# A change to a kernel

A Trainium2 kernel in raw Bass. Each change is traced through the code before it is run; then its result is given, and at the end why.

## The inputs

From the reference program:

~~~python
kernel_name = 'mk_adaln_attn_ffn_d2_seqx_r8_2f8465'
~~~

The reference program's inputs, by name, type and shape:

~~~text
x: float32 [16, 128, 128]
itok_B_0_7: int32 [16]
fside_Bx2_0: float32 [16, 2]
condB_angle: float32 [16]
condB_zX: float32 [16]
condB_zY: float32 [16]
condB_zR: float32 [16]
itok_B_0_2: int32 [16]
L0_cond_weight: float32 [8, 128, 128]
L0_cond_bias: float32 [8, 128]
L0_attn_W_key: float32 [16, 128, 64]
L0_attn_W_query: float32 [16, 128, 64]
L0_attn_W_values: float32 [16, 128, 64]
L0_attn_W_output: float32 [16, 64, 128]
L0_attn_Bias_key: float32 [16, 64]
L0_attn_Bias_query: float32 [16, 64]
L0_attn_Bias_values: float32 [16, 64]
L0_attn_Bias_output: float32 [128]
L0_ffn_Wqkv: float32 [6, 128, 3072]
L0_ffn_q_scale: float32 [6, 64]
L0_ffn_k_scale: float32 [6, 64]
L0_ffn_Wo: float32 [6, 1024, 128]
L0_ffn_ln_g: float32 [6, 128]
L0_ffn_ln_b: float32 [6, 128]
L0_ffn_W1: float32 [6, 128, 682]
L0_ffn_b1: float32 [6, 682]
L0_ffn_W2: float32 [6, 341, 128]
L0_ffn_b2: float32 [6, 128]
L1_attn_Wq: float32 [128, 128]
L1_attn_Wk: float32 [128, 128]
L1_attn_Wv: float32 [128, 256]
L1_attn_Wg: float32 [128, 256]
L1_attn_Wgk1: float32 [128, 16]
L1_attn_Wgk2: float32 [16, 128]
L1_attn_bgk2: float32 [128]
L1_attn_Wo: float32 [256, 128]
L1_attn_rms_w: float32 [64]
L1_cond2_expert_wi: float32 [4, 128, 512]
L1_cond2_expert_wo: float32 [4, 512, 128]
L1_cond2_share_wi: float32 [3, 128, 512]
L1_cond2_share_wo: float32 [3, 512, 128]
L1_cond2_gate_vecs: float32 [3, 4]
L1_cond2_gate_w1: float32 [512, 128]
L1_cond2_gate_w2: float32 [128, 4]
L1_ffn_Wg: float32 [128, 8]
L1_ffn_bg: float32 [8]
L1_ffn_W1: float32 [8, 128, 128]
L1_ffn_b1: float32 [8, 128]
L1_ffn_W2: float32 [8, 128, 128]
L1_ffn_b2: float32 [8, 128]
~~~

## The kernel

This version passes the check below. Parts that the changes do not touch are left out, as marked.

~~~python
from contextlib import ExitStack
import numpy as np
import concourse.bass as bass
from concourse import mybir
F32 = mybir.dt.float32
BF16 = mybir.dt.bfloat16
I32 = mybir.dt.int32
ALU = mybir.AluOpType
ACT = mybir.ActivationFunctionType
AX = mybir.AxisListType
B = 16
P = 128
N = B * P
HALF = P // 2
CH = 4
CW = CH * P
NCH = B // CH
HEADS, HD = 16, 64
# ... lines 19 to 23 left out
DEPTH = 6
LOCAL = DEPTH * TICKS
WINDOW = 32
INNER = int(P * 4 * 2 / 3)
FCH = [(0, P), (P, P), (2 * P, INNER - 2 * P)]
SUBJ = 8
# ... lines 30 to 33 left out
SIDE, WIN = 16, 32
TILES = P // SIDE
QUADS = P // WIN
RG_STEPS = TILES // 2
# ... lines 38 to 48 left out
PI_BELOW = 3.1415925
GLH, GLK, GLV, RANK = 4, 32, 64, 16
# ... lines 51 to 58 stand in the diff
FFN_FIRST, FFN_EVERY = TICKS // NCH + L_PROJ, TICKS // NCH
F_SHIFT, F_MEAN, F_SQUARE, F_VAR, F_SPREAD, F_GATE, F_GELU, F_UP, F_DOWN = 0, 1, 2, 3, 5, 6, 10, 11, 14
SLOTS = LOCAL + L_PROJ + FFN_EVERY + 2
LOAD_UP, LOAD_DOWN = 17, 20
SLOT_V = ((0, 1), (0, 0), (1, 1))
BAND = 2 * WINDOW
# ... lines 65 to 85 left out
class Semaphores:
    def __init__(self, sem):
# ... lines 88 to 96 left out
        self.consts_set = sem("consts_set")
# ... lines 98 to 106 left out
        self.out_ready = sem("out_ready")
        self.out_stored = sem("out_stored")
        self.out_turned = sem("out_turned")
# ... lines 110 to 132 left out
        self.rg_consts = sem("rg_consts")
# ... lines 134 to 162 left out
        self.g_added = sem("g_added")
        self.g_steps = sem("g_steps")
# ... lines 165 to 173 left out
        self.g_rms = sem("g_rms")
        self.g_sg = sem("g_sg")
# ... lines 176 to 196 stand in the diff
        self.m_hot = sem("m_hot")
        self.m_up = sem("m_up")
        self.m_masked = sem("m_masked")
        self.m_y = sem("m_y")
# ... lines 201 to 203 left out
        self.m_gelu = sem("m_gelu")
        self.m_added = sem("m_added")
# ... lines 206 to 234 left out
        self.added = sem("attn_added")
def build(nc, d, out):
    with ExitStack() as ctx:
        def sb(name, shape, dt=F32):
            return ctx.enter_context(nc.sbuf_tensor(name, shape, dt))
        def sem(name):
            return ctx.enter_context(nc.semaphore(name))
        bank = [ctx.enter_context(nc.psum_tensor(f"bank{i}", [P, 512], F32)) for i in range(6)]
        scores = ctx.enter_context(nc.psum_tensor("scores", [P, 2, 512], F32))
        qk_ps = bank[0:2]
# ... lines 245 to 253 left out
        XT = sb("XT", [P, N])
        ZT = sb("ZT", [P, N])
        ident = sb("ident", [P, P])
# ... lines 257 to 262 left out
        ones = sb("ones", [P, P])
# ... lines 264 to 281 left out
        sq = [sb(f"sq{i}", [P, 512]) for i in range(2)]
# ... lines 283 to 286 left out
        qn = [qn_pair[:, i, :] for i in range(2)]
# ... lines 288 to 290 left out
        t2 = [t2_pair[:, i, :] for i in range(2)]
        qr_pair = sb("qr_pair", [P, 2, 512])
        qr = [qr_pair[:, i, :] for i in range(2)]
        qkT = [sb(f"qkT{i}", [P, 512]) for i in range(2)]
# ... lines 295 to 301 left out
        on = [sb(f"on{i}", [P, GV]) for i in range(2)]
# ... lines 303 to 308 left out
        step = sb("step", [P, 3, B])
# ... lines 310 to 325 left out
        xf = [sb(f"xf{i}", [P, CW]) for i in range(2)]
# ... lines 327 to 333 left out
        mask_wide, pick_wide = t1[0][:, 0:BAND], oT[1][0:ME, 0:ME * P]
# ... lines 335 to 352 left out
        e_up_w = sb("e_up_w", [P, 4 * F])
        e_spare = rg_win[:, :, :, :].rearrange("p b g w -> p (b g w)")
        e_down_w, e_sel = e_spare[:, 0:4 * F], (e_spare[:, 4 * F:8 * F], e_spare[:, 8 * F:12 * F])
# ... lines 356 to 362 left out
        rg_line = e_up_w[:, 0:4 * B * TILES]
        rg_centre = e_up_w[:, 512:512 + 2 * B * RG_GROUPS].rearrange("p (i n) -> p i n", i=2)
# ... lines 365 to 388 stand in the diff
            return e_down_w[:, e * F:(e + 1) * F].rearrange("p (j e) -> p j e", j=FJ) if e < 4 \
                else share_down[:, e - 4, :, :]
# ... lines 391 to 395 left out
        def over(ap, shape, axis):
            return ap.unsqueeze(axis).to_broadcast(shape)
# ... lines 398 to 400 left out
        def _(sp):
# ... lines 402 to 455 left out
            def load_up(up):
                sp.dma_start(w1[:, :], up).then_inc(s.wffn_loaded, 16)
            def load_down(dn):
                sp.dma_start(w2[:, 0:2, :], dn[0:2 * P, :].rearrange("(j p) e -> p j e", p=P))\
# ... lines 460 to 466 stand in the diff
            sp.wait_ge(s.rg_params, 64)
            for b in range(B):
                sp.wait_ge(a.added, b + 1)
# ... lines 470 to 487 left out
            sp.dma_start(share_down[:, :, :, :],
                         d["L1_cond2_share_wo"].rearrange("e (j p) f -> p e j f", p=P)).then_inc(s.e_loaded, 16)
            sp.dma_start(gw1[:, :, :], d["L1_cond2_gate_w1"].rearrange("(k p) f -> p k f", p=P))\
                .then_inc(s.e_loaded, 16)
            sp.dma_start(gw2[:, :], d["L1_cond2_gate_w2"]).then_inc(s.e_loaded, 16)
            sp.dma_start(typew[:, :], d["L1_cond2_gate_vecs"].rearrange("t e -> (t e)").partition_broadcast(P))\
# ... lines 494 to 500 stand in the diff
            for t in range(LOCAL + 32):
# ... lines 502 to 534 left out
                if l and l < DEPTH and t % TICKS == LOAD_DOWN:
                    sp.wait_ge(s.lf_y, l * NCH)
                    load_down(d["L0_ffn_W2"][l])
            sp.wait_ge(a.y_ready, B + LOCAL)
            sp.dma_start(m_w1[:, :].rearrange("p (e i) -> p e i", e=ME), d["L1_ffn_W1"].rearrange("e p i -> p e i"))\
# ... lines 540 to 549 stand in the diff
        def ends(kind, u):
# ... lines 551 to 935 left out
        def ffn_step(u):
            c, step = divmod(u - FFN_FIRST, FFN_EVERY)
            return (c, step) if 0 <= c < DEPTH * NCH else (None, None)
        def ffn_last(u):
            c, step = divmod(u - FFN_FIRST - F_DOWN - 2, FFN_EVERY)
# ... lines 941 to 946 stand in the diff
                pe.wait_ge(a.pT_moved, TICKS + t)
                pe.wait_ge(a.v_moved, TICKS + min(u - 1 - L_V, LOCAL - 1) + 1)
                for r in range(2):
                    mm = pe.transpose(pTl_ps[:, r * P:(r + 1) * P], pr[t % 2][:, r * P:(r + 1) * P], ident[:, :])
# ... lines 951 to 1057 left out
            def down(c, j):
                l, w = c // NCH, FCH[j][1]
                if j == 0:
                    pe.wait_ge(s.lf_gated, 3 * c + 3)
                    pe.wait_ge(s.wffn_loaded, l * 48 + 48)
                mm = pe.matmul(ffn_ps[:, :], w2[0:w, j, :], hg[j][0:w, :], start=(j == 0), stop=(j == 2))
                if j == 2:
                    mm.then_inc(s.lf_y, 1)
# ... lines 1066 to 1087 left out
        def dve_local(dve):
            def tables(l):
# ... lines 1090 to 1094 left out
                for f in range(2):
                    mine, other = slice(f * HD // 2, (f + 1) * HD // 2), slice((1 - f) * HD // 2, (2 - f) * HD // 2)
# ... lines 1097 to 1137 left out
            def state(c):
                l, at = c // NCH, slice(c % NCH * CW, (c % NCH + 1) * CW)
# ... lines 1140 to 1146 stand in the diff
                if live(t) and bursts(u - 1):
                    dve.wait_ge(a.v_ready, TICKS + t + 1)
# ... lines 1149 to 1168 left out
                if live(t) and t % GROUPS == GROUPS - 1:
                    b = t // GROUPS
                    dve.wait_ge(a.y_ready, B + t + 1)
                    at = slice(b % B * P, (b % B + 1) * P)
# ... lines 1173 to 1204 left out
                if live(t):
# ... lines 1206 to 1208 left out
                    dve.tensor_reduce(ss[t % 2][:, :, 0], heads(sq[t % 2][:, :]), AX.X, ALU.add).then_inc(a.summed, 1)
                    if t >= 2:
                        dve.wait_ge(a.rs_ready, t - 1)
                    dve.wait_ge(a.summed, t + 1)
# ... lines 1213 to 1218 stand in the diff
                    if live(u - L_PROB):
                        dve.wait_ge(a.o_ready, TICKS + u - L_PROB + 1)
                    dve.wait_ge(a.exp_ready, TICKS + t - 1)
                    dve.tensor_reduce(negmax[t % 2][:, :].rearrange("p (r a) -> p r a", r=2),
                                      sl_ps.rearrange("p r (a k) -> p r a k", a=2), AX.X, ALU.max, negate=True)\
                        .then_inc(a.negmax_ready, 1)
        def act_local(act):
# ... lines 1226 to 1245 left out
            for u in range(SLOTS):
# ... lines 1247 to 1252 left out
                if live(t):
# ... lines 1254 to 1256 left out
                    for h in range(GH):
                        ex = act.activation(pr[t % 2][:, h * BAND:(h + 1) * BAND],
                                            sl_ps[:, h // 2, h % 2 * BAND:(h % 2 + 1) * BAND],
                                            ACT.Exp, bias=negmax[t % 2][:, h:h + 1],
                                            scale=1.0, accum_out=sums[t % 2][:, h:h + 1])
# ... lines 1262 to 1277 left out
                if live(t) and not bursts(u - 1):
                    act.wait_ge(a.pT_ready, TICKS + t + 1)
                    act.wait_ge(a.o_ready, TICKS + t - 1)
                    act.copy(pT[t % 2][:, 0:GB], pTl_ps).then_inc(a.pT_moved, 1)
                t = u - L_TURN
                if live(t) and not bursts(u):
# ... lines 1284 to 1289 stand in the diff
                        act.wait_ge(s.lf_state, (b - B) // CH + 1)
                    if b >= 2:
                        act.wait_ge(a.v_ready, TICKS + u - GROUPS)
                    shift(xs[b % 2], ZT[:, b % B * P:(b % B + 1) * P], s.xs_ready)
# ... lines 1294 to 1332 left out
        def gla_pe(pe, c):
            at = bass.ds(c * CW, CW)
# ... lines 1335 to 1392 left out
            def ordered(ins):
                step_no[0] += 1
                ins.then_inc(s.g_steps, 1)
                dve.wait_ge(s.g_steps, c * GLA_STEPS + step_no[0])
# ... lines 1397 to 1439 left out
            def masked(j):
                k = c * CH + j
                dve.wait_ge(s.g_a, k + 1)
                if j >= 2:
                    dve.wait_ge(s.g_o, k - 1)
                dve.tensor_tensor(ga[j % 2][:, :].rearrange("p (h c t) -> p h c t", h=GLH, c=2),
                                  scores[:, j % 2, :].rearrange("p (c h t) -> p h c t", h=GLH, c=2),
                                  over(gmask[:, :].rearrange("p (c t) -> p c t", c=2), [P, GLH, 2, HALF], 1),
                                  ALU.mult).then_inc(s.g_masked, 1)
# ... lines 1449 to 1471 left out
        def gla_act(act, c):
# ... lines 1473 to 1482 left out
            act.activation(seqs_of(ge[:, :])[:, :, 0:HALF], seqs_of(gn[:, :])[:, :, 0:HALF], ACT.Exp,
                           scale=1.0 / GATE_NORM).then_inc(s.g_exp, 1)
# ... lines 1485 to 1511 left out
        def gla_pool(pool, c):
            for j in range(CH):
# ... lines 1514 to 1705 stand in the diff
                              ALU.is_equal).then_inc(s.m_equal, 1)
            dve.wait_ge(s.m_equal, c + 1)
            ordered(dve.tensor_tensor(by_seq(m_logits[:, :]), by_seq(m_logits[:, :]), over(m_rank[:, :], [P, CH, ME], 1),
# ... lines 1709 to 1732 stand in the diff
            pe.wait_ge(s.const_loaded, 16 * 7)
            for c in range(NCH):
# ... lines 1735 to 1754 left out
            pe.wait_ge(s.rg_consts, 9)
            pe_local(pe)
            pe.wait_ge(s.lf_state, DEPTH * NCH)
            pe.wait_ge(s.x_final, NCH)
# ... lines 1759 to 1779 stand in the diff
            dve.memset(ones[:, :], 1.0).then_inc(s.rg_consts, 1)
            dve.memset(mean_w[:, :], 1.0 / P).then_inc(s.rg_consts, 1)
            dve.memset(xs[0][HALF:P, 0:1], 0.0).then_inc(s.rg_consts, 1)
            dve.memset(xs[1][HALF:P, 0:1], 0.0).then_inc(s.rg_consts, 1)
            for i in range(2):
                dve.memset(xf[i][HALF:P, :].rearrange("p (b t) -> p b t", b=CH)[:, :, 0:1], 0.0)\
                    .then_inc(s.rg_consts, 1)
            rigid_phase(dve)
# ... lines 1788 to 1794 stand in the diff
            for c in range(2):
                dve.wait_ge(s.cond_turned, c + 1)
                dve.tensor_copy(condT[:, 4 * c:4 * c + 4, 0:P], scores[:, c, :].rearrange("p (s o) -> p s o", s=4))\
# ... lines 1798 to 1810 left out
            for c in range(NCH):
                at = slice(c * CW, (c + 1) * CW)
                dve.wait_ge(s.lf_state, (DEPTH - 1) * NCH + c + 1)
                dve.tensor_tensor(XT[:, at], XT[:, at], ZT[:, at], ALU.add).then_inc(s.x_final, 1)
            dve.wait_ge(s.x_final, NCH)
# ... lines 1816 to 1836 stand in the diff
            act.dma_start(offset[:, :, :], d["fside_Bx2_0"].partition_broadcast(P)).then_inc(s.rg_params, 16)
# ... lines 1838 to 1843 left out
            act_local(act)
# ... lines 1845 to 1870 stand in the diff
    half = np.arange(0, HD, 2, dtype=np.float64)
    freqs = tok[:, None] / 10000.0 ** (half / HD)[None, :]
    scale = ((half + 0.4 * HD) / (1.4 * HD))[None, :] ** ((tok - P // 2) / (WINDOW // 2))[:, None]
    two = lambda t: np.concatenate([t, t], 1)
    qk = np.stack([8.0 * two(scale), 1.0 / two(scale)], 1)
# ... lines 1876 to 1920 left out
~~~

## The check

Each version is built for the chip and then run in the instruction-level simulator with its race detector on. The run must end, and the outputs must be finite and agree with the reference within bounds. A version can fail by a data race, a semaphore race, a deadlock, NaN or inf, wrong values, a read of memory that it has not written, or a refusal by the build. The simulator fills memory that was never written with NaN and refuses most reads of bytes that still belong to an earlier tile. The race detector takes semaphore waits and drains, with what follows from them, as order. Queue order serves between TensorE's matmuls and transposes, except in the row-tile case below; on another engine it does not order a compute instruction's write after an earlier compute instruction's read, whatever the distance. It also counts as data races, when nothing orders them, two engines on one PSUM bank and 32-partition quadrant, reads included; two matmuls from different row tiles of one tiling mode into one bank and quadrant; and two Pool instructions in which different Q7 cores both read or both write the same 16 partitions, the cores being counted from each operand's start partition. A wait on an engine's compute instruction covers its earlier compute instructions. Most reads of SBUF or PSUM bytes last written under another tensor's name are refused, padding included.

## Change 1, to the kernel above

~~~diff
--- before.py
+++ after.py
@@ -51,8 +51,9 @@
 GATE_NORM = 16.0
 GLA_STEPS = 6 + 3 + 1 + 2 * CH
 TYPES, F, FJ, NEXP = 3, 512, 4, 7
-E_FREE, E_DOWN = 2, 10
+PAIRS, JOBS, MJOBS = B // 2, 5 * B, NCH * 8
 ME = 8
+M_FIRST = 60
 D_PREP, D_QKV, D_NORM, D_ROPE, D_TURN = 1, 2, 3, 4, 5
 D_V, D_SCORE, D_EXP, D_REC, D_PROB, D_OUT, D_PROJ = 6, 6, 7, 8, 9, 10, 11
 L_QKV, L_ROPE, L_TURN, L_SCORE, L_V, L_EXP, L_PROB, L_PROJ = 1, 2, 3, 4, 4, 5, 6, 7
@@ -176,21 +177,20 @@
         self.g_v_moved = sem("g_v_moved")
         self.x_final = sem("x_final")
         self.e_loaded = sem("e_loaded")
-        self.e_first = sem("e_first")
         self.e_gate_made = sem("e_gate_made")
         self.e_gate_read = sem("e_gate_read")
         self.e_steps = sem("e_steps")
+        self.e_mixed = sem("e_mixed")
         self.e_arg = sem("e_arg")
         self.e_exp = sem("e_exp")
-        self.e_scales = sem("e_scales")
+        self.e_typed = sem("e_typed")
+        self.m_zeroed = sem("m_zeroed")
         self.e_chosen = sem("e_chosen")
         self.e_up = sem("e_up")
         self.e_relu = sem("e_relu")
         self.e_moved = sem("e_moved")
         self.e_down = sem("e_down")
-        self.e_scaled = sem("e_scaled")
         self.m_loaded = sem("m_loaded")
-        self.m_copied = sem("m_copied")
         self.m_logit = sem("m_logit")
         self.m_onehot = sem("m_onehot")
         self.m_turned = sem("m_turned")
@@ -365,24 +365,22 @@
         rg_near = e_up_w[:, 1024:1024 + 2 * B * RG_GROUPS].rearrange("p (i n) -> p i n", i=2)
         rg_spot = e_up_w[:, 1536:1536 + B * RG_GROUPS]
         gw1, gw2 = l0_biases[:, 3 * F:].rearrange("p (k f) -> p k f", k=4), sb("gw2", [P, 4])
-        first = sb("first", [P, B])
-        gate_h = xf[0][:, 0:NEXP * FJ * B]
-        gate_in, gate_hid = sb("gate_in", [P, 4 * B]), sb("gate_hid", [P, B])
-        gate_p, gate_max, gate_diag = sb("gate_p", [B, 4]), sb("gate_max", [B, 1]), sb("gate_diag", [B, 4 * B])
+        gate_in, gate_hid = sb("gate_in", [P, 4, 2]), sb("gate_hid", [P, 2])
+        gate_p, gate_max = sb("gate_p", [P, 2, 4]), sb("gate_max", [P, 2])
         typew, typem = sb("typew", [P, TYPES * 4]), sb("typem", [P, TYPES])
         typei, etype = sb("typei", [P, B], I32), sb("etype", [1, B], I32)
         typef, is_type = sb("typef", [P, B]), sb("is_type", [P, B, TYPES])
-        pick, expw = sb("pick", [P, 4 * B]), sb("expw", [P, 4 * B])
-        scale5 = sb("scale5", [P, B, 5])
-        e_scale = [sb(f"e_scale{i}", [P, 5]) for i in range(2)]
+        pick = sb("pick", [P, TYPES * B])
+        type_scale = sb("type_scale", [P, B, 2])
         e_h = t1
         m_w1, m_w2 = wv, wo[:, :, :].rearrange("p c e -> p (c e)")
-        m_pick = sb("m_pick", [ME, ME * P], BF16)
-        m_b2 = sb("m_b2", [ME, P])
-        m_hotT, m_hot16 = qkT[0][0:ME, :], sb("m_hot16", [ME, CW], BF16)
+        m_pick = sb("m_pick", [P, ME * P], BF16)
+        m_b2 = sb("m_b2", [P, P])
+        m_hotT = qkT[0]
+        m_hot16 = [sb("m_hot16", [P, CW], BF16)[:, :], e_spare[:, 12 * F:12 * F + CW // 2].bitcast(BF16)]
         m_gate, m_gate_b, m_rank = sb("m_gate", [P, ME]), sb("m_gate_b", [P, ME]), sb("m_rank", [P, ME])
         m_logits, m_hot, m_max = sb("m_logits", [P, CH * ME]), sb("m_hot", [P, CH * ME]), sb("m_max", [P, CH])
-        m_src, m_g, m_h = sq[0], t2, qn
+        m_g, m_h = t2, qn
         def up_of(e):
             return e_up_w[:, e * F:(e + 1) * F] if e < 4 else share_up[:, (e - 4) * F:(e - 3) * F]
         def down_of(e):
@@ -460,7 +458,7 @@
                     .then_inc(s.wffn_loaded, 16)
                 sp.dma_start(w2[0:FCH[2][1], 2, :], dn[2 * P:INNER, :]).then_inc(s.wffn_loaded, 16)
             load_up(d["L0_ffn_W1"][0])
-            sp.wait_ge(s.consts_set, 4)
+            sp.wait_ge(s.consts_set, 7)
             sp.wait_ge(s.rg_params, 48)
             sp.dma_start(rg_images.rearrange("(p r n) -> p r n", p=P, r=5), over(rg_zero, [P, 5, RG_SIZE // P // 5], 1))\
                 .then_inc(s.rg_params, 16)
@@ -494,7 +492,7 @@
                 .then_inc(s.e_loaded, 16)
             sp.dma_start(typei[:, :], d["itok_B_0_2"].partition_broadcast(P)).then_inc(s.e_loaded, 16)
             sp.dma_start(etype[:, :], d["itok_B_0_2"].unsqueeze(0)).then_inc(s.e_loaded, 16)
-            sp.dma_start(m_b2[:, :], d["L1_ffn_b2"]).then_inc(s.m_loaded, 16)
+            sp.dma_start(m_b2[0:ME, :], d["L1_ffn_b2"]).then_inc(s.m_loaded, 16)
             sp.dma_start(m_gate[:, :], d["L1_ffn_Wg"]).then_inc(s.m_loaded, 16)
             sp.dma_start(m_gate_b[:, :], d["L1_ffn_bg"].partition_broadcast(P)).then_inc(s.m_loaded, 16)
             sp.dma_start(m_rank[:, :], d["c_rank"]).then_inc(s.m_loaded, 16)
@@ -540,10 +538,11 @@
                 .then_inc(s.m_loaded, 16)
             sp.dma_start(m_w2.rearrange("p (e i) -> p e i", e=ME), d["L1_ffn_W2"].rearrange("e p i -> p e i"))\
                 .then_inc(s.m_loaded, 16)
-            sp.wait_ge(s.out_ready, 4)
-            sp.dma_start(out.rearrange("b t f -> t b f"), ZT[:, :].rearrange("p (b f) -> p b f", b=B))\
-                .then_inc(s.out_stored, 16)
-            sp.wait_ge(s.out_stored, 16)
+            for c in range(NCH):
+                sp.wait_ge(s.out_ready, c + 1)
+                sp.dma_start(out[CH * c:CH * (c + 1)].rearrange("b t f -> t b f"),
+                             ZT[:, c * CW:(c + 1) * CW].rearrange("p (b f) -> p b f", b=CH)).then_inc(s.out_stored, 16)
+            sp.wait_ge(s.out_stored, 16 * NCH)
         def starts(kind, u):
             t = u - D_PREP
             return t // GROUPS if runs(kind, u, D_PREP) and t % GROUPS == 0 else None
@@ -941,6 +940,31 @@
             return c if step == 0 and 0 <= c < DEPTH * NCH else None
         def bursts(u):
             return ffn_step(u)[1] == F_GELU
+        def types_dve(dve):
+            step_no = [0]
+            def ordered(ins):
+                step_no[0] += 1
+                ins.then_inc(s.e_steps, 1)
+                dve.wait_ge(s.e_steps, step_no[0])
+            dve.wait_ge(s.e_loaded, 16 * 9)
+            tw = typew[:, :].rearrange("p (t e) -> p t e", t=TYPES)
+            ordered(dve.tensor_reduce(typem[:, :], tw, AX.X, ALU.max))
+            ordered(dve.tensor_tensor(tw, tw, over(typem[:, :], [P, TYPES, 4], 2), ALU.subtract))
+            ordered(dve.tensor_scalar(typew[:, :], typew[:, :], 10.0, None, ALU.mult))
+            dve.sem_inc(s.e_arg, 1)
+            ordered(dve.tensor_copy(typef[:, :], typei[:, :]))
+            for t in range(TYPES):
+                ordered(dve.tensor_scalar(is_type[:, :, t], typef[:, :], float(t), None, ALU.is_equal))
+            dve.wait_ge(s.e_exp, 1)
+            ordered(dve.tensor_reduce(typem[:, :], tw, AX.X, ALU.add))
+            ordered(dve.reciprocal(typem[:, :], typem[:, :]))
+            ordered(dve.tensor_tensor(tw, tw, over(typem[:, :], [P, TYPES, 4], 2), ALU.mult))
+            by_type = pick[:, :].rearrange("p (b t) -> p b t", b=B)
+            for i in range(2):
+                ordered(dve.tensor_tensor(by_type, is_type[:, :, :], over(typew[:, i:i + 11:5], [P, B, TYPES], 1),
+                                          ALU.mult))
+                dve.tensor_reduce(type_scale[:, :, i], by_type, AX.X, ALU.add).then_inc(s.e_typed, 1)
+                dve.wait_ge(s.e_typed, i + 1)
         def pe_local(pe):
             def turn_probs(t, u):
                 pe.wait_ge(a.p_scaled, TICKS + t + 1)
@@ -1140,7 +1164,6 @@
                 dve.wait_ge(s.lf_y, c + 1)
                 dve.scalar_tensor_tensor(ZT[:, at], ffn_ps[:, :], cols[:, R_B2 + l:R_B2 + l + 1], ZT[:, at],
                                          ALU.add, ALU.add).then_inc(s.lf_state, 1)
-            dve.wait_ge(s.consts_set, 4)
             tables(0)
             for u in range(SLOTS):
                 t = u - L_EXP
@@ -1213,6 +1236,8 @@
                     dve.tensor_reduce(ssc[t % 2][:, :], ss[t % 2][:, :, :], AX.X, ALU.max).then_inc(a.clamped, 1)
                 if u % TICKS == TICKS // 2 and u // TICKS + 1 < DEPTH:
                     tables(u // TICKS + 1)
+                if u == LOCAL + L_PROJ + 2:
+                    types_dve(dve)
                 t = u - L_SCORE
                 if live(t):
                     dve.wait_ge(a.sc_ready, TICKS + t + 1)
@@ -1284,6 +1309,9 @@
                     act.wait_ge(a.qkT_ready, TICKS + t + 1)
                     act.wait_ge(a.sc_ready, TICKS + t - 1)
                     act.copy(qkT[t % 2][:, :], turn_ps[:, :]).then_inc(a.qkT_moved, 1)
+                if u == LOCAL + L_PROJ + 2:
+                    act.wait_ge(s.e_arg, 1)
+                    act.activation(typew[:, :], typew[:, :], ACT.Exp).then_inc(s.e_exp, 1)
                 if live(u) and u % GROUPS == 0:
                     b = u // GROUPS
                     if b >= B:
@@ -1514,192 +1542,224 @@
                 k = c * CH + j
                 pool.wait_ge(s.g_mean, k + 1)
                 pool.tensor_tensor(grs[j % 2][:, :], gss[j % 2][:, :], neg_half[:, 0:GLH], ALU.pow).then_inc(s.g_rms, 1)
-        def gate_pe(pe):
+        def gate_at(n):
+            i, step = divmod(n - 10, 10)
+            return (i, step) if n >= 10 else (None, None)
+        def experts_pe(pe):
+            hid_ps, logit_ps = scores[:, 1, 0:2], scores[:, 1, 8:16]
+            def up(n):
+                b, x = divmod(n, 5)
+                if x == 0:
+                    pe.wait_ge(s.e_chosen, 2 * b + 2)
+                if n >= 2:
+                    pe.wait_ge(s.e_relu, n - 1)
+                w = e_sel[b % 2][:, x * F:(x + 1) * F] if x < 2 else up_of(2 + x)
+                for j in range(FJ):
+                    mm = pe.matmul(bank[n % 2][:, j * P:(j + 1) * P], w[:, j * P:(j + 1) * P], XT[:, b * P:(b + 1) * P],
+                                   start=True, stop=True)
+                mm.then_inc(s.e_up, 1)
+            def down(n):
+                b, x = divmod(n, 5)
+                pe.wait_ge(s.e_relu, n + 1)
+                if x == 0 and b >= 4:
+                    pe.wait_ge(s.e_moved, b - 3)
+                w = e_sel[b % 2][:, (2 + x) * F:(3 + x) * F].rearrange("p (j e) -> p j e", j=FJ) if x < 2 \
+                    else down_of(2 + x)
+                part = max(x - 1, 0) * P
+                for j in range(FJ):
+                    mm = pe.matmul(bank[2 + b % 4][:, part:part + P], w[:, j, :], e_h[n % 2][:, j * P:(j + 1) * P],
+                                   start=(x != 1 and j == 0), stop=(x != 0 and j == FJ - 1))
+                mm.then_inc(s.e_down, 1)
+            def hidden(i):
+                pe.wait_ge(s.e_gate_read, 4 * i + 2)
+                for k in range(4):
+                    mm = pe.matmul(hid_ps, gw1[:, k, :], gate_in[:, k, :], start=(k == 0), stop=(k == 3))
+                mm.then_inc(s.e_gate_made, 1)
+            def logits(i):
+                pe.wait_ge(s.e_gate_read, 4 * i + 3)
+                for u in range(2):
+                    mm = pe.matmul(logit_ps[:, 4 * u:4 * u + 4], gate_hid[:, u:u + 1].to_broadcast([P, P]), gw2[:, :],
+                                   start=True, stop=True)
+                mm.then_inc(s.e_gate_made, 1)
             pe.wait_ge(s.e_loaded, 16 * 9)
-            pe.wait_ge(s.e_first, 1)
-            for e in range(NEXP):
-                for j in range(FJ):
-                    at = (e * FJ + j) * B
-                    mm = pe.matmul(bank[0][:, at:at + B], up_of(e)[:, j * P:(j + 1) * P], first[:, :],
-                                   start=True, stop=True)
-            mm.then_inc(s.e_gate_made, 1)
-            pe.wait_ge(s.e_gate_read, 1)
-            for e in range(NEXP):
-                for j in range(FJ):
-                    at = (e * FJ + j) * B
-                    mm = pe.matmul(bank[1][:, e * B:(e + 1) * B], down_of(e)[:, j, :], gate_h[:, at:at + B],
-                                   start=(j == 0), stop=(j == FJ - 1))
-            mm.then_inc(s.e_gate_made, 1)
-            pe.wait_ge(s.e_gate_read, 3)
-            for k in range(4):
-                mm = pe.matmul(bank[2][:, 0:B], gw1[:, k, :], gate_in[:, k * B:(k + 1) * B], start=(k == 0),
-                               stop=(k == 3))
-            mm.then_inc(s.e_gate_made, 1)
-            pe.wait_ge(s.e_gate_read, 4)
-            pe.matmul(bank[3][0:B, 0:4], gate_hid[:, :], gw2[:, :], start=True, stop=True).then_inc(s.e_gate_made, 1)
-            pe.wait_ge(s.e_gate_read, 5)
-            pe.matmul(bank[4][:, 0:4 * B], ones[0:B, :], gate_diag[:, :], start=True, stop=True)\
-                .then_inc(s.e_gate_made, 1)
-        def gate_dve(dve):
+            up(0)
+            for n in range(JOBS):
+                if n + 1 < JOBS:
+                    up(n + 1)
+                down(n)
+                i, step = gate_at(n)
+                if step == 2:
+                    hidden(i)
+                if step == 4:
+                    logits(i)
+                if n == M_FIRST:
+                    moe_logits(pe, 0)
+                if n == M_FIRST + 4:
+                    moe_turn(pe, 0)
+            pe.wait_ge(s.m_loaded, 16 * 6)
+            hidden(PAIRS - 1)
+            moe_up(pe, 0)
+            logits(PAIRS - 1)
+        def relu_dve(dve, n):
+            b, x = divmod(n, 5)
+            dve.wait_ge(s.e_up, n + 1)
+            dve.wait_ge(s.e_relu, n)
+            if n >= 2:
+                dve.wait_ge(s.e_down, n - 1)
+            if x < 2:
+                dve.tensor_scalar(e_h[n % 2][:, :], bank[n % 2][:, :], type_scale[:, b, x:x + 1], 0.0, ALU.mult, ALU.max)\
+                    .then_inc(s.e_relu, 1)
+            else:
+                dve.tensor_scalar(e_h[n % 2][:, :], bank[n % 2][:, :], 0.0, None, ALU.max).then_inc(s.e_relu, 1)
+        def experts_dve(dve):
             step_no = [0]
             def ordered(ins):
                 step_no[0] += 1
-                ins.then_inc(s.e_steps, 1)
-                dve.wait_ge(s.e_steps, step_no[0])
-            dve.wait_ge(s.g_added, NCH)
-            dve.tensor_copy(first[:, :].unsqueeze(2), XT[:, :].rearrange("p (b t) -> p b t", b=B)[:, :, 0:1])\
-                .then_inc(s.e_first, 1)
-            dve.wait_ge(s.e_loaded, 16 * 9)
-            tw = typew[:, :].rearrange("p (t e) -> p t e", t=TYPES)
-            ordered(dve.tensor_reduce(typem[:, :], tw, AX.X, ALU.max))
-            ordered(dve.tensor_tensor(tw, tw, over(typem[:, :], [P, TYPES, 4], 2), ALU.subtract))
-            ordered(dve.tensor_scalar(typew[:, :], typew[:, :], 10.0, None, ALU.mult))
-            dve.sem_inc(s.e_arg, 1)
-            dve.wait_ge(s.e_exp, 1)
-            ordered(dve.tensor_reduce(typem[:, :], tw, AX.X, ALU.add))
-            ordered(dve.reciprocal(typem[:, :], typem[:, :]))
-            ordered(dve.tensor_tensor(tw, tw, over(typem[:, :], [P, TYPES, 4], 2), ALU.mult))
-            ordered(dve.tensor_copy(typef[:, :], typei[:, :]))
-            for t in range(TYPES):
-                ins = dve.tensor_scalar(is_type[:, :, t], typef[:, :], float(t), None, ALU.is_equal)
-                ordered(ins)
-            for i in range(2):
-                ordered(dve.tensor_tensor(pick[:, 0:B * TYPES].rearrange("p (b t) -> p b t", b=B), is_type[:, :, :],
-                                          over(typew[:, i:i + 11:5], [P, B, TYPES], 1), ALU.mult))
-                ordered(dve.tensor_reduce(scale5[:, :, i], pick[:, 0:B * TYPES].rearrange("p (b t) -> p b t", b=B),
-                                          AX.X, ALU.add))
-            ordered(dve.memset(expw[:, :], 0.0))
-            ew = expw[:, :].rearrange("p (e b) -> p e b", e=4)
-            for t in range(TYPES):
-                for i in range(2):
-                    ordered(dve.scalar_tensor_tensor(ew[:, t + i, :], is_type[:, :, t], typew[:, 5 * t + i:5 * t + i + 1],
-                                                     ew[:, t + i, :], ALU.mult, ALU.add))
-            dve.wait_ge(s.e_gate_made, 1)
-            dve.tensor_scalar(gate_h[:, :], bank[0][:, 0:NEXP * FJ * B], 0.0, None, ALU.max).then_inc(s.e_gate_read, 1)
-            dve.wait_ge(s.e_gate_made, 2)
-            ordered(dve.tensor_tensor(pick[:, 0:4 * B], bank[1][:, 0:4 * B], expw[:, :], ALU.mult))
-            dve.tensor_reduce(gate_in[:, 0:B], pick[:, 0:4 * B].rearrange("p (e b) -> p b e", e=4), AX.X, ALU.add)\
-                .then_inc(s.e_gate_read, 1)
-            dve.tensor_copy(gate_in[:, B:4 * B], bank[1][:, 4 * B:7 * B]).then_inc(s.e_gate_read, 1)
-            dve.wait_ge(s.e_gate_made, 3)
-            dve.tensor_scalar(gate_hid[:, :], bank[2][:, 0:B], 0.0, None, ALU.max).then_inc(s.e_gate_read, 1)
-            dve.wait_ge(s.e_gate_made, 4)
-            ordered(dve.tensor_reduce(gate_max[:, :], bank[3][0:B, 0:4], AX.X, ALU.max))
-            ordered(dve.tensor_scalar(gate_p[:, :], bank[3][0:B, 0:4], gate_max[:, :], None, ALU.subtract))
-            dve.sem_inc(s.e_arg, 1)
-            dve.wait_ge(s.e_exp, 2)
-            ordered(dve.tensor_reduce(gate_max[:, :], gate_p[:, :], AX.X, ALU.add))
-            ordered(dve.reciprocal(gate_max[:, :], gate_max[:, :]))
-            ordered(dve.tensor_scalar(gate_p[:, :], gate_p[:, :], gate_max[:, :], None, ALU.mult))
-            dve.tensor_tensor(gate_diag[:, :].rearrange("p (b k) -> p b k", b=B), over(gate_p[:, :], [B, B, 4], 1),
-                              over(ident[0:B, 0:B], [B, B, 4], 2), ALU.mult).then_inc(s.e_gate_read, 1)
-            dve.wait_ge(s.e_gate_made, 5)
-            ga_ = bank[4][:, 0:4 * B].rearrange("p (b k) -> p b k", b=B)
-            ordered(dve.tensor_copy(scale5[:, :, 2:5], ga_[:, :, 1:4]))
-            dve.tensor_tensor(scale5[:, :, 0:2], scale5[:, :, 0:2], ga_[:, :, 0:1].to_broadcast([P, B, 2]), ALU.mult)\
-                .then_inc(s.e_scales, 1)
-        def gate_act(act):
-            act.wait_ge(s.e_arg, 1)
-            act.activation(typew[:, :], typew[:, :], ACT.Exp).then_inc(s.e_exp, 1)
-            act.wait_ge(s.e_arg, 2)
-            act.activation(gate_p[:, :], gate_p[:, :], ACT.Exp).then_inc(s.e_exp, 1)
-        def experts_pe(pe, i):
-            def up(u, x):
-                job = i * 10 + u * 5 + x
-                parity = (u * 5 + x) % 2
-                if x == 0:
-                    pe.wait_ge(s.e_chosen, i * 4 + u * 2 + 2)
-                pe.wait_ge(s.e_relu, job - 1 + E_FREE)
-                w = e_sel[u][:, x * F:(x + 1) * F] if x < 2 else up_of(2 + x)
-                for j in range(FJ):
-                    mm = pe.matmul(bank[parity][:, j * P:(j + 1) * P], w[:, j * P:(j + 1) * P],
-                                   XT[:, bass.ds((i * 2 + u) * P, P)], start=True, stop=True)
-                mm.then_inc(s.e_up, 1)
-            def down(u, x):
-                job = i * 10 + u * 5 + x
-                parity = (u * 5 + x) % 2
-                pe.wait_ge(s.e_relu, job + 1 + E_FREE)
-                if x == 0:
-                    pe.wait_ge(s.e_moved, i * 2 + u - 1 + E_FREE)
-                w = e_sel[u][:, (2 + x) * F:(3 + x) * F].rearrange("p (j e) -> p j e", j=FJ) if x < 2 else down_of(2 + x)
-                for j in range(FJ):
-                    mm = pe.matmul(bank[2 + u][:, 0:P], w[:, j, :], e_h[parity][:, j * P:(j + 1) * P],
-                                   start=(x == 0 and j == 0), stop=(x == 4 and j == FJ - 1))
-                mm.then_inc(s.e_down, 1)
-            jobs = [(u, x) for u in range(2) for x in range(5)]
-            up(*jobs[0])
-            for n, job in enumerate(jobs):
-                if n + 1 < len(jobs):
-                    up(*jobs[n + 1])
-                down(*job)
-        def experts_relu(eng, i, mine):
-            for u in range(2):
-                for x in range(5):
-                    job, parity = i * 10 + u * 5 + x, (u * 5 + x) % 2
-                    if parity != mine:
-                        continue
-                    eng.wait_ge(s.e_up, job + 1)
-                    eng.wait_ge(s.e_relu, job + E_FREE)
-                    eng.wait_ge(s.e_down, job - 1 + E_DOWN)
-                    if x <= 1:
-                        eng.wait_ge(s.e_scaled, i * 2 + u + 1)
-                    if mine:
-                        eng.tensor_scalar(e_h[parity][:, :], bank[parity][:, :], e_scale[u][:, x:x + 1], 0.0,
-                                          ALU.mult, ALU.max).then_inc(s.e_relu, 1)
-                    else:
-                        eng.activation(e_h[parity][:, :], bank[parity][:, :], ACT.Relu,
-                                       scale=e_scale[u][:, x:x + 1]).then_inc(s.e_relu, 1)
-                if mine:
-                    eng.wait_ge(s.e_down, i * 10 + u * 5 + 5 + E_DOWN)
-                    eng.tensor_copy(ZT[:, bass.ds((i * 2 + u) * P, P)], bank[2 + u][:, 0:P]).then_inc(s.e_moved, 1)
-        def experts_scale(dve, i):
-            for u in range(2):
-                dve.tensor_copy(e_scale[u][:, :].unsqueeze(1), scale5[:, bass.ds(i * 2 + u, 1), :])\
-                    .then_inc(s.e_scaled, 1)
-        def experts_pool(pool, i):
-            for u in range(2):
-                b = i * 2 + u
-                pool.wait_ge(s.e_down, b * 5 - 8 + E_DOWN)
-                who = pool.value_load(etype[0:1, bass.ds(b, 1)], min_val=0, max_val=TYPES - 1)
-                pool.tensor_copy(e_sel[u][:, 0:2 * F], e_up_w[:, bass.ds(who * F, 2 * F)]).then_inc(s.e_chosen, 1)
-                pool.tensor_copy(e_sel[u][:, 2 * F:4 * F], e_down_w[:, bass.ds(who * F, 2 * F)]).then_inc(s.e_chosen, 1)
-        def moe_pe(pe, c):
-            pe.wait_ge(s.m_copied, c + 1)
+                ins.then_inc(s.g_steps, 1)
+                dve.wait_ge(s.g_steps, NCH * GLA_STEPS + step_no[0])
+            def first_token(b):
+                dve.wait_ge(s.e_down, 5 * b + 5)
+                dve.tensor_copy(gate_in[:, :, b % 2], bank[2 + b % 4][:, 0::P]).then_inc(s.e_gate_read, 1)
+            def hidden(i):
+                dve.wait_ge(s.e_gate_made, 2 * i + 1)
+                dve.tensor_scalar(gate_hid[:, :], scores[:, 1, 0:2], 0.0, None, ALU.max).then_inc(s.e_gate_read, 1)
+            def logits(i):
+                dve.wait_ge(s.e_gate_made, 2 * i + 2)
+                logit = scores[:, 1, 8:16].rearrange("p (u k) -> p u k", u=2)
+                ordered(dve.tensor_reduce(gate_max[:, :], logit, AX.X, ALU.max))
+                dve.tensor_tensor(gate_p[:, :, :], logit, over(gate_max[:, :], [P, 2, 4], 2), ALU.subtract)\
+                    .then_inc(s.e_gate_read, 1)
+            def combine(i):
+                dve.wait_ge(s.e_exp, i + 2)
+                ordered(dve.tensor_reduce(gate_max[:, :], gate_p[:, :, :], AX.X, ALU.add))
+                ordered(dve.reciprocal(gate_max[:, :], gate_max[:, :]))
+                ordered(dve.tensor_tensor(gate_p[:, :, :], gate_p[:, :, :], over(gate_max[:, :], [P, 2, 4], 2), ALU.mult))
+                for k in range(4):
+                    for u in range(2):
+                        b = 2 * i + u
+                        to, part, by = ZT[:, b * P:(b + 1) * P], bank[2 + b % 4][:, k * P:(k + 1) * P], gate_p[:, u, k:k + 1]
+                        if k:
+                            dve.wait_ge(s.e_mixed, 6 * i + 2 * k - 1 + u)
+                            mix = dve.scalar_tensor_tensor(to, part, by, to, ALU.mult, ALU.add)
+                        else:
+                            mix = dve.tensor_scalar(to, part, by, None, ALU.mult)
+                        mix.then_inc(s.e_mixed if k < 3 else s.e_moved, 1)
+            dve.wait_ge(s.e_typed, 2)
+            for n in range(1, JOBS, 2):
+                relu_dve(dve, n)
+                if n % 10 == 7:
+                    first_token(2 * (n // 10))
+                i, step = gate_at(n)
+                if step == 1:
+                    first_token(2 * i + 1)
+                if step == 3:
+                    hidden(i)
+                if step == 5:
+                    logits(i)
+                if step == 7:
+                    combine(i)
+                if n == M_FIRST + 1:
+                    moe_choose(dve, 0)
+                if n == M_FIRST + 5:
+                    moe_hot(dve, 0)
+            first_token(B - 1)
+            hidden(PAIRS - 1)
+            logits(PAIRS - 1)
+            combine(PAIRS - 1)
+        def experts_act(act):
+            def soften(i):
+                act.wait_ge(s.e_gate_read, 4 * i + 4)
+                act.activation(gate_p[:, :, :], gate_p[:, :, :], ACT.Exp).then_inc(s.e_exp, 1)
+            for n in range(0, JOBS, 2):
+                b, x = divmod(n, 5)
+                act.wait_ge(s.e_up, n + 1)
+                if n:
+                    act.wait_ge(s.e_relu, n)
+                    act.wait_ge(s.e_down, n - 1)
+                if x < 2:
+                    act.wait_ge(s.e_typed, 2)
+                act.activation(e_h[n % 2][:, :], bank[n % 2][:, :], ACT.Relu,
+                               scale=type_scale[:, b, x:x + 1] if x < 2 else 1.0).then_inc(s.e_relu, 1)
+                i, step = gate_at(n)
+                if step == 6:
+                    soften(i)
+            soften(PAIRS - 1)
+        def choose(pool, b):
+            if b >= 2:
+                pool.wait_ge(s.e_down, b * 5 - 8)
+            who = pool.value_load(etype[0:1, b:b + 1], min_val=0, max_val=TYPES - 1)
+            pool.tensor_copy(e_sel[b % 2][:, 0:2 * F], e_up_w[:, bass.ds(who * F, 2 * F)]).then_inc(s.e_chosen, 1)
+            pool.tensor_copy(e_sel[b % 2][:, 2 * F:4 * F], e_down_w[:, bass.ds(who * F, 2 * F)]).then_inc(s.e_chosen, 1)
+        def chunk(c):
+            return slice(c * CW, (c + 1) * CW)
+        def spot_of(c):
+            return scores[:, min(c, 1), :]
+        def y_of(c):
+            return scores[:, 0, :] if c % 2 == 0 else bank[5][:, :]
+        def moe_logits(pe, c):
+            pe.wait_ge(s.e_moved, CH * c + CH)
+            if c == 1:
+                pe.wait_ge(s.e_gate_read, 4 * PAIRS)
             for j in range(CH):
-                mm = pe.matmul(bank[0][:, j * ME:(j + 1) * ME], m_src[:, j * P:(j + 1) * P], m_gate[:, :],
-                               start=True, stop=True)
+                mm = pe.matmul(spot_of(c)[:, j * ME:(j + 1) * ME], ZT[:, (CH * c + j) * P:(CH * c + j + 1) * P],
+                               m_gate[:, :], start=True, stop=True)
             mm.then_inc(s.m_logit, 1)
+        def moe_turn(pe, c):
             pe.wait_ge(s.m_onehot, c + 1)
             for j in range(CH):
-                mm = pe.transpose(bank[1][0:ME, j * P:(j + 1) * P], m_hot[:, j * ME:(j + 1) * ME], ident[:, :])
+                mm = pe.transpose(spot_of(c)[0:ME, j * P:(j + 1) * P], m_hot[:, j * ME:(j + 1) * ME], ident[:, :])
             mm.then_inc(s.m_turned, 1)
-            pe.wait_ge(s.m_hot, 2 * c + 2)
-            y = scores[:, 0, :]
-            pe.matmul(y, m_b2[:, :], m_hotT[:, :], start=True, stop=False)
-            def up(e):
-                if e >= 2:
-                    pe.wait_ge(s.m_masked, c * ME + e - 1)
-                pe.matmul(bank[2 + e % 2][:, :], m_w1[:, e * P:(e + 1) * P], m_src[:, :], start=True, stop=True)
-                pe.matmul(bank[4 + e % 2][:, :], m_pick[:, e * P:(e + 1) * P], m_hot16[:, :], start=True, stop=True)\
-                    .then_inc(s.m_up, 1)
-            up(0)
-            for e in range(ME):
-                if e + 1 < ME:
-                    up(e + 1)
-                pe.wait_ge(s.m_masked, c * ME + e + 1)
-                mm = pe.matmul(y, m_w2[:, e * P:(e + 1) * P], m_h[e % 2][:, :], start=False, stop=(e == ME - 1))
-            mm.then_inc(s.m_y, 1)
-        def moe_dve(dve, c):
-            at = bass.ds(c * CW, CW)
+        def moe_up(pe, k):
+            c, e = divmod(k, ME)
+            if e == 0:
+                pe.wait_ge(s.m_hot, 2 * c + 2)
+            if k >= 2:
+                pe.wait_ge(s.m_masked, k - 1)
+            pe.matmul(bank[k % 2][:, :], m_w1[:, e * P:(e + 1) * P], ZT[:, chunk(c)], start=True, stop=True)
+            pe.matmul(bank[2 + k % 2][:, :], m_pick[:, e * P:(e + 1) * P], m_hot16[c % 2], start=True, stop=True)\
+                .then_inc(s.m_up, 1)
+        def moe_pe(pe):
+            def down(k):
+                c, e = divmod(k, ME)
+                if e == 0:
+                    if c >= 2:
+                        pe.wait_ge(s.m_added, c - 1)
+                    pe.matmul(y_of(c), m_b2[:, :], m_hotT[:, :], start=True, stop=False)
+                pe.wait_ge(s.m_masked, k + 1)
+                mm = pe.matmul(y_of(c), m_w2[:, e * P:(e + 1) * P], m_h[k % 2][:, :], start=False, stop=(e == ME - 1))
+                if e == ME - 1:
+                    mm.then_inc(s.m_y, 1)
+            def turn_out(c):
+                pe.wait_ge(s.m_added, c + 1)
+                pe.wait_ge(s.e_moved, B)
+                if c:
+                    pe.wait_ge(s.out_ready, c)
+                for j in range(CH):
+                    mm = pe.transpose(bank[4][:, j * P:(j + 1) * P], XT[:, (CH * c + j) * P:(CH * c + j + 1) * P],
+                                      ident[:, :])
+                mm.then_inc(s.out_turned, 1)
+            for k in range(MJOBS):
+                c, e = divmod(k, ME)
+                if k + 1 < MJOBS:
+                    moe_up(pe, k + 1)
+                down(k)
+                if e == 1 and c + 1 < NCH:
+                    moe_logits(pe, c + 1)
+                if e == 5 and c + 1 < NCH:
+                    moe_turn(pe, c + 1)
+                if e == 3 and c:
+                    turn_out(c - 1)
+            turn_out(NCH - 1)
+        def moe_choose(dve, c):
             step_no = [0]
             def ordered(ins):
                 step_no[0] += 1
                 ins.then_inc(s.m_steps, 1)
                 dve.wait_ge(s.m_steps, c * 3 + step_no[0])
             by_seq = lambda ap: ap.rearrange("p (b e) -> p b e", b=CH)
-            dve.tensor_copy(m_src[:, :], ZT[:, at]).then_inc(s.m_copied, 1)
+            dve.wait_ge(s.m_loaded, 16 * 4)
             dve.wait_ge(s.m_logit, c + 1)
-            ordered(dve.tensor_tensor(by_seq(m_logits[:, :]), by_seq(bank[0][:, 0:CH * ME]),
+            ordered(dve.tensor_tensor(by_seq(m_logits[:, :]), by_seq(spot_of(c)[:, 0:CH * ME]),
                                       over(m_gate_b[:, :], [P, CH, ME], 1), ALU.add))
             ordered(dve.tensor_reduce(m_max[:, :], by_seq(m_logits[:, :]), AX.X, ALU.max))
             dve.tensor_tensor(by_seq(m_logits[:, :]), by_seq(m_logits[:, :]), over(m_max[:, :], [P, CH, ME], 2),
@@ -1709,24 +1769,49 @@
                                       ALU.mult))
             dve.tensor_reduce(m_max[:, :], by_seq(m_logits[:, :]), AX.X, ALU.max).then_inc(s.m_first, 1)
             dve.wait_ge(s.m_first, c + 1)
+            if c:
+                dve.wait_ge(s.m_turned, c)
             dve.tensor_tensor(by_seq(m_hot[:, :]), by_seq(m_logits[:, :]), over(m_max[:, :], [P, CH, ME], 2),
                               ALU.is_equal).then_inc(s.m_onehot, 1)
+        def moe_hot(dve, c):
+            dve.wait_ge(s.m_zeroed, 2)
             dve.wait_ge(s.m_turned, c + 1)
-            dve.tensor_copy(m_hotT[:, :], bank[1][0:ME, :]).then_inc(s.m_hot, 1)
-            dve.tensor_copy(m_hot16[:, :], bank[1][0:ME, :]).then_inc(s.m_hot, 1)
-            for e in range(ME):
-                dve.wait_ge(s.m_gelu, c * ME + e + 1)
-                dve.tensor_tensor(m_h[e % 2][:, :], m_g[e % 2][:, :], bank[4 + e % 2][:, :], ALU.mult)\
+            dve.tensor_copy(m_hotT[0:ME, :], spot_of(c)[0:ME, :]).then_inc(s.m_hot, 1)
+            dve.tensor_copy(m_hot16[c % 2][0:ME, :], spot_of(c)[0:ME, :]).then_inc(s.m_hot, 1)
+        def moe_dve(dve):
+            def masked(k):
+                dve.wait_ge(s.m_gelu, k + 1)
+                if k >= 2:
+                    dve.wait_ge(s.m_up, k + 1)
+                dve.tensor_tensor(m_h[k % 2][:, :], m_g[k % 2][:, :], bank[2 + k % 2][:, :], ALU.mult)\
                     .then_inc(s.m_masked, 1)
-            dve.wait_ge(s.m_y, c + 1)
-            dve.tensor_tensor(XT[:, at], XT[:, at], scores[:, 0, :], ALU.add).then_inc(s.m_added, 1)
-        def moe_act(act, c):
-            for e in range(ME):
-                act.wait_ge(s.m_up, c * ME + e + 1)
-                if e >= 2:
-                    act.wait_ge(s.m_masked, c * ME + e - 1)
-                act.activation(m_g[e % 2][:, :], bank[2 + e % 2][:, :], ACT.Gelu,
+            def added(c):
+                dve.wait_ge(s.m_y, c + 1)
+                dve.tensor_tensor(XT[:, chunk(c)], XT[:, chunk(c)], y_of(c), ALU.add).then_inc(s.m_added, 1)
+            for k in range(MJOBS):
+                c, e = divmod(k, ME)
+                masked(k)
+                if e == 0 and c:
+                    added(c - 1)
+                if e == 2 and c + 1 < NCH:
+                    moe_choose(dve, c + 1)
+                if e == 6 and c + 1 < NCH:
+                    moe_hot(dve, c + 1)
+            added(NCH - 1)
+        def moe_act(act):
+            def leave(c):
+                act.wait_ge(s.out_turned, c + 1)
+                act.copy(ZT[:, chunk(c)], bank[4][:, :]).then_inc(s.out_ready, 1)
+            for k in range(MJOBS):
+                c, e = divmod(k, ME)
+                act.wait_ge(s.m_up, k + 1)
+                if k >= 2:
+                    act.wait_ge(s.m_masked, k - 1)
+                act.activation(m_g[k % 2][:, :], bank[k % 2][:, :], ACT.Gelu,
                                bias=cols[:, R_MB1 + e:R_MB1 + e + 1]).then_inc(s.m_gelu, 1)
+                if e == 5 and c:
+                    leave(c - 1)
+            leave(NCH - 1)
         @block.tensor
         def _(pe):
             pe.wait_ge(s.x_loaded, 32)
@@ -1759,21 +1844,8 @@
             pe.wait_ge(s.g_loaded, 16 * 17)
             with pe.Fori(0, NCH) as c:
                 gla_pe(pe, c)
-            gate_pe(pe)
-            pe.sem_inc(s.e_down, E_DOWN)
-            with pe.Fori(0, B // 2) as i:
-                experts_pe(pe, i)
-            pe.wait_ge(s.m_loaded, 16 * 6)
-            with pe.Fori(0, NCH) as c:
-                moe_pe(pe, c)
-            pe.wait_ge(s.m_added, NCH)
-            for c in range(NCH):
-                if c >= 2:
-                    pe.wait_ge(s.out_ready, c - 1)
-                for j in range(CH):
-                    mm = pe.transpose(qk_ps[c % 2][:, j * P:(j + 1) * P], XT[:, (CH * c + j) * P:(CH * c + j + 1) * P],
-                                      ident[:, :])
-                mm.then_inc(s.out_turned, 1)
+            experts_pe(pe)
+            moe_pe(pe)
         @block.vector
         def _(dve):
             dve.memset(rows[:, :], 0.0).then_inc(s.rows_zeroed, 1)
@@ -1788,7 +1860,8 @@
             dve.wait_ge(s.const_loaded, 16 * 7)
             dve.tensor_copy(ident16[:, :], ident[:, :]).then_inc(s.rg_consts, 1)
             dve.tensor_copy(local_mask[:, :], mask_wide).then_inc(s.rg_consts, 1)
-            dve.tensor_copy(m_pick[:, :], pick_wide).then_inc(s.rg_consts, 1)
+            dve.wait_ge(s.consts_set, 7)
+            dve.tensor_copy(m_pick[0:ME, :], pick_wide).then_inc(s.rg_consts, 1)
             for c in range(NCH):
                 dve.wait_ge(s.x_turned, c + 1)
                 dve.tensor_copy(XT[:, c * CW:(c + 1) * CW], qk_ps[c % 2][:, :]).then_inc(s.x_state, 1)
@@ -1816,21 +1889,8 @@
             dve.wait_ge(s.g_loaded, 16 * 17)
             with dve.Fori(0, NCH) as c:
                 gla_dve(dve, c)
-            gate_dve(dve)
-            dve.wait_ge(s.e_scales, 1)
-            dve.sem_inc(s.e_relu, E_FREE)
-            dve.sem_inc(s.e_moved, E_FREE)
-            with dve.Fori(0, B // 2) as i:
-                experts_scale(dve, i)
-                experts_relu(dve, i, 1)
-            dve.wait_ge(s.e_moved, B + E_FREE)
-            dve.wait_ge(s.m_loaded, 16 * 6)
-            with dve.Fori(0, NCH) as c:
-                moe_dve(dve, c)
-            dve.wait_ge(s.m_added, NCH)
-            for c in range(NCH):
-                dve.wait_ge(s.out_turned, c + 1)
-                dve.tensor_copy(ZT[:, c * CW:(c + 1) * CW], qk_ps[c % 2][:, :]).then_inc(s.out_ready, 1)
+            experts_dve(dve)
+            moe_dve(dve)
         @block.scalar
         def _(act):
             act.dma_start(angle[:, :], d["condB_angle"].partition_broadcast(P)).then_inc(s.rg_params, 16)
@@ -1845,26 +1905,31 @@
             act.wait_ge(s.lf_state, DEPTH * NCH)
             with act.Fori(0, NCH) as c:
                 gla_act(act, c)
-            gate_act(act)
-            with act.Fori(0, B // 2) as i:
-                experts_relu(act, i, 0)
-            with act.Fori(0, NCH) as c:
-                moe_act(act, c)
+            experts_act(act)
+            moe_act(act)
         @block.gpsimd
         def _(pool):
             pool.memset(neg_half[:, :], -0.5).then_inc(s.consts_set, 1)
             for i in range(2):
                 pool.memset(ss[i][:, :, 1], L2_EPS).then_inc(s.consts_set, 1)
             pool.memset(rg_zero, 0.0).then_inc(s.consts_set, 1)
+            pool.memset(m_pick[:, :], 0.0).then_inc(s.consts_set, 1)
+            pool.memset(m_b2[:, :], 0.0).then_inc(s.consts_set, 1)
+            pool.memset(m_hot16[0], 0.0).then_inc(s.consts_set, 1)
             pool.wait_ge(s.ids_loaded, 16)
             pool.wait_ge(s.cond_state, 4)
             pool_images(pool)
             pool_local(pool)
+            pool.memset(m_hot16[1], 0.0).then_inc(s.m_zeroed, 1)
+            pool.wait_ge(s.e_loaded, 16 * 9)
+            for b in range(2):
+                choose(pool, b)
             with pool.Fori(0, NCH) as c:
                 gla_pool(pool, c)
-            pool.wait_ge(s.e_loaded, 16 * 9)
-            with pool.Fori(0, B // 2) as i:
-                experts_pool(pool, i)
+            pool.wait_ge(s.g_added, NCH)
+            pool.memset(m_hotT[:, :], 0.0).then_inc(s.m_zeroed, 1)
+            for b in range(2, B):
+                choose(pool, b)
 def constants():
     f = np.float32
     tok = np.arange(P)
~~~

### Trace

1. Hunks in order.
- Constants: `E_FREE` and `E_DOWN` go; `PAIRS=8`, `JOBS=80`, `MJOBS=32`, `M_FIRST=60` come.
- Semaphores: `e_mixed`, `e_typed`, `m_zeroed` replace `e_first`, `e_scales`, `e_scaled`, `m_copied`.
- Buffers: `gate_*` shrink to pairs; `m_pick`, `m_b2`, `m_hotT`, `m_hot16` span 128 partitions; `m_hot16[1]` lies in `e_spare[:, 12F:12F+256]`; `m_src` goes.
- SP: `consts_set` 7, `m_b2[0:ME]`, four output stores.
- `types_dve` and its Exp enter slot `LOCAL + L_PROJ + 2`; the `consts_set` 4 wait before `tables(0)` goes.
- Gate and expert loops are unrolled; banks 2..5 hold four column parts per sequence; `scores` 1 holds gate values.
- MoE is unrolled, and its first logits and turn run inside the expert loop at n=60 and 64.
- Engine bodies: the PE wait on `m_loaded` 96 stays behind the expert loop; DVE's becomes 64; Pool gains memsets and an early `choose`.

2. Are the `consts_set` counts right? Pool gives 1+2+1+3 = 7. SP waits for 7 before its DMA into `m_b2`, and DVE waits for 7 before `m_pick[0:ME]`. That earlier DVE wait also covers the removed one.

3. Types. With TICKS 64 the slot is 393, inside SLOTS. Each compute step passes `ordered`, or increments `e_typed` and is followed by a wait for it; `pick` is rewritten for i=1 only after `e_typed` 1. `typew[:, i:i+11:5]` picks columns i, 5+i, 10+i. ACT waits for `e_arg` 1, DVE for `e_exp` 1. The surrounding FFN lines are left out, so the slot's full wait order is not visible.

4. First expert jobs. `up(0)` waits for `e_chosen` 2, which Pool now gives before GLA. Is XT of b=0 final? PE's last GLA chunk consumes DVE results such as `g_masked`, issued after chunk 0's add. From b=2 on, `e_chosen` follows `g_added` 4. GLA's bank names and any aliases of `t1` are left out; nothing is concluded about banks 0 to 2.

5. Relu trips. n=0: ACT waits for `e_up` 1 and `e_typed` 2. n=1: DVE waits for `e_up` 2 and `e_relu` 1. n=41: `e_up` 42, `e_relu` 41, `e_down` 40. n=79: `e_relu` 79, `e_down` 78. The two engines increment `e_relu` strictly in turn, and `e_down` n-1 releases `e_h[n%2]`. No wrong-increment case arises.

6. Bank parts. x=0 and x=1 accumulate in part 0, with start only at x=0; x=2, 3, 4 start parts 1, 2, 3. By the Trainium skill's PSUM page a later start clears bits, not data, and part 0 is already complete. b=4 at n=20 waits for `e_moved` 1; combine(0) runs at DVE n=17. b=15 waits for 12. The bank reuse is closed.

7. Gate counts for pair 0: first tokens at n=7 and 11, hidden 13, logits 15, exp 16, combine 17. PE's waits are 2 and 3, ACT's 4, `e_exp` 2. For i=7 they are 30, 31, 32 and 9. `e_mixed` in combine(0) is awaited at 1,2,3,4,5,6, matching the write two instructions back on the same ZT part.

8. Does logits(1) overwrite `gate_p` while combine(0)'s last mix may still read it? relu(21) waits for `e_relu` 21, which needs relu(19), issued after that mix; its completion covers the mix. For pair 7, `e_down` 80 needs relu(79), issued after combine(6). Same-engine order is therefore carried by waits.

9. `choose(2)` waits for `e_down` 2, when jobs 0 and 1 have used `e_sel[0]`. `who` is at most 2, so the slice ends at 4F. `m_hot16[1]` needs 6400 columns of `rg_win`, whose shape is left out.

10. Inputs of `moe_logits(pe, 0)` at n=60. It waits only for `e_moved` 4, which covers ZT of sequences 0 to 3. The matmul also reads `m_gate[:, :]`. Who orders that load? `sp.dma_start(m_gate[:, :], d["L1_ffn_Wg"]).then_inc(s.m_loaded, 16)` signals only `m_loaded`. PE's wait `pe.wait_ge(s.m_loaded, 16 * 6)` stands after all 80 jobs. The old code had it before `moe_pe`.

11. Could another wait carry it? `e_loaded` 144 counts other DMAs. The `e_moved` 4 producers passed `e_loaded` and `e_typed`, not `m_loaded`. DVE's `dve.wait_ge(s.m_loaded, 16 * 4)` comes at n=61, in `moe_choose`, after the PE read. Later FFN loads on SP's queue do signal `wffn_loaded`. However, the skill's DMA page says completion is not FIFO per issuing engine, so those are not taken here as proof that `m_gate` landed. No printed wait on `m_loaded` links the load and the PE read; SP lines 502 to 534 are unseen.

12. DVE's wait for 64 is weak too. Six DMAs increment `m_loaded`, and the `m_w1` and `m_w2` loads are issued after `a.y_ready` with no printed `m_loaded` wait before them. Their 32 increments can stand in for unfinished gate or rank loads. This wait follows the PE read of step 10.

13. Remaining MoE. `moe_up(0)` writes bank 2 after `e_gate_read` 30, which covers combine(6). `y_of(1)`=bank 5 is written after `m_masked` signals issued behind combine(7). k=2: `m_up` 3 follows down(0), freeing `m_h[0]`. k=31: `m_gelu` 32. The chunk 1 logits wait for `e_gate_read` 32 before reusing `scores` 1. `m_hotT` rows 0:8 are rewritten after `m_turned` c+1, behind the bias matmul that read them. `m_zeroed` 2 covers the zero rows.

14. Output. `turn_out(0)` at k=11 waits for `m_added` 1; `leave(0)` writes ZT chunk 0 behind `out_turned` 1, and SP stores on `out_ready` 1. The last trip gives 4 and 64 stored. It holds.

15. Weighing. The `m_gate` read at n=60, which no printed `m_loaded` wait orders, exists on every schedule, and it precedes the ambiguous `m_loaded` 64 wait. A data race between the DMA write and the PE read is the forecast. A detector that takes one queue's DMAs as ordered, or a wait in unseen SP lines, would clear both. The semaphore race ranks second.

Verdict before the run: it fails with a data race (chance of passing: 40 in 100).

### Result

The version failed with a semaphore race.

~~~text
SemaphoreRace: DVE (I-43433) waits for semaphore $207 m_loaded >= 64, which can be met by SP (I-176) (incremented it to 16), SP (I-177) (incremented it to 32), SP (I-178) (incremented it to 48), SP (I-179) (incremented it to 64) and also by SP (I-178) (incremented it to 48), SP (I-179) (incremented it to 64), SP (I-3078) (incremented it to 80), SP (I-3079) (incremented it to 96): on hardware the wait may pass after either.
~~~

## Trying a fix

Step 12 found this: SP (I-3078) and (I-3079), likely the `m_w1` and `m_w2` loads, can bring `m_loaded` to DVE's 64 before SP (I-176) and (I-177) complete. SP must wait for 64 before issuing them. Step 10's unguarded `m_gate` read on PE needs the same count.

~~~diff
--- before.py
+++ after.py
@@ -535,4 +535,5 @@
                     load_down(d["L0_ffn_W2"][l])
             sp.wait_ge(a.y_ready, B + LOCAL)
+            sp.wait_ge(s.m_loaded, 16 * 4)
             sp.dma_start(m_w1[:, :].rearrange("p (e i) -> p e i", e=ME), d["L1_ffn_W1"].rearrange("e p i -> p e i"))\
                 .then_inc(s.m_loaded, 16)
@@ -1698,4 +1699,5 @@
             return scores[:, 0, :] if c % 2 == 0 else bank[5][:, :]
         def moe_logits(pe, c):
+            pe.wait_ge(s.m_loaded, 16 * 4)
             pe.wait_ge(s.e_moved, CH * c + CH)
             if c == 1:
~~~

The two late increments now follow SP's wait for 64, hence the four increments that DVE and PE count. PE's new wait orders the `m_gate` load before the matmuls at n=60. No deadlock follows: the first four loads are issued before the loop whose results SP awaits. The main risk is a second fault in aliases hidden by left-out lines, such as the size of `rg_win` or earlier users of `t1` and the banks. Chance of passing: 73 in 100.

The patched version passed the check.

The pass confirms that SP's wait for 64 before the two late loads makes the DVE count unambiguous; the patched version was not run on a chip. This cures the fault and keeps the early DVE wait; it gives up only issuing the late loads before the four small ones have landed. PE's added wait was not tested alone. "unguarded" holds for printed `m_loaded` waits only, so "needs" is not proven.

## Why change 1 failed

An increment that a wait did not count is safe when it is ordered after the wait, or after the increments that the wait counted. The late pair had neither order. The Trainium skill's DMA page supports the hazard: completion is not FIFO per issuing engine. Before the change, DVE and PE each waited for `16 * 6`, the total, which only all six can meet.

On a chip, stale data would need a small load still in flight after the whole local phase, which is unlikely; not run.

The trace in hindsight. The forecast was a data race; the result was a semaphore race. Step 12 reached the cause, "Their 32 increments can stand in for unfinished gate or rank loads", but step 15 put it second.

The ranking rested on "it precedes the ambiguous `m_loaded` 64 wait". Steps 11, 12 and 15 are false in this order: in `moe_choose`, DVE's `m_loaded` wait comes before its `m_logit` wait. The `e_up` 62 and `e_relu` 61 that `relu_dve` awaits at n=61 do not need `moe_logits(pe, 0)`, so DVE can pass the `m_loaded` wait before the PE read. Even the right order of that read would not settle an ambiguous count, which needs only a wait that two different sets of increments can meet, with nothing to order them. Here the signs were in print: six increments, a threshold of 64, and no printed `m_loaded` wait before the last two.

Steps 10 and 11 found no printed wait on `m_loaded` that orders the PE read of `m_gate`, and step 15 made that read the forecast. The failing run reported no data race there, and the patched version adds a wait before the read, so the runs do not show whether it was already ordered. Step 11 had noted that SP lines 502 to 534 were unseen, so ranking that read first was too strong.

To carry over. When a change lowers a wait on a semaphore that several DMAs share, count all increments that can be outstanding. If any are ordered neither behind that wait nor behind the increments it counts, either order them so or wait for a count that includes them too.
